# A change to a kernel

A Trainium2 kernel in raw Bass. Each change is traced through the code before it is run; then its result is given, and at the end why.

## The inputs

The reference program's inputs, by name, type and shape:

~~~text
x: float32 [1024, 512]
src: int32 [16384]
dst: int32 [16384]
edge_weight: float32 [16384]
L0_gnn_W: float32 [512, 512]
L0_gnn_bias: float32 [512]
L0_ffn_Wg: float32 [64, 512]
L0_ffn_bg: float32 [64]
L0_ffn_gamma: float32 [64, 512]
L0_ffn_beta: float32 [64, 512]
L0_ffn_W1: float32 [64, 512, 256]
L0_ffn_b1: float32 [64, 256]
L0_ffn_W3: float32 [64, 512, 256]
L0_ffn_b3: float32 [64, 256]
L0_ffn_W2: float32 [64, 256, 512]
L0_ffn_b2: float32 [64, 512]
L0_ffn_gs: float32 [512]
L0_ffn_bs: float32 [512]
L0_ffn_Ws1: float32 [512, 32]
L0_ffn_bs1: float32 [32]
L0_ffn_Ws3: float32 [512, 32]
L0_ffn_bs3: float32 [32]
L0_ffn_Ws2: float32 [32, 512]
L0_ffn_bs2: float32 [512]
~~~

## The kernel

This version passes the check below. Parts that the changes do not touch are left out, as marked.

~~~python
import numpy as np
import concourse.bass as bass
from concourse import mybir
from contextlib import ExitStack
N, D = 1024, 512
EDGES = 16384
EXPERTS, HID, HS = 64, 256, 32
EPS = 1e-5
P = 128
NB = N // P
DC = D // P
HC = HID // P
TILES = EDGES // P
WIN = 16
QUAD = 4
QUADS = TILES // QUAD
# ... lines 17 to 23 stand in the diff
LIST = 2 * N
CHUNKS = LIST // CAP
PAIRS = EXPERTS // 2
OVER = 2 * N // CAP
STEPS = N // P
REC = 2
RING = 8
SLOTS = RING // 2 + 2
XG, AHEAD = 4, 4
YS = 4
NOWHERE = 60000.0
def moe_gnn(nc, x, src, dst, ew, W, bias, Wg, bg, gamma, beta, W1, b1, W3, b3, W2, b2,
# ... lines 36 to 40 left out
    ds = bass.ds
    ctx = ExitStack()
    with ctx:
        def sb(name, shape, dt=f32):
            return ctx.enter_context(nc.sbuf_tensor(name, shape, dt))
        def sem(name):
            return ctx.enter_context(nc.semaphore(name))
        nx_rows = nc.dram_tensor("nx_rows", (N, D), f32).ap()
        slots = nc.dram_tensor("slots", (EXPERTS * LIST + P, REC), f32).ap()
        totals = nc.dram_tensor("totals", (2 * N, D), f32).ap()
        w13 = sb("w13", [P, RING, 2, DC, HID])
        w2 = sb("w2", [P, RING, HC, D])
        X = sb("X", [P, NB, D])
        A = sb("A", [P, (N + WIN) * 8])
        HW = sb("HW", [P, NB, D])
        GW = sb("GW", [P, DC, D])
        osl = sb("osl", [P, 2, 8, P])
        M = sb("M", [P, 2, QUAD, P])
        xh = sb("xh", [P, 2, D])
        xhT = sb("xhT", [P, 2, DC, P])
        AT = sb("AT", [P, 2, NB, P])
        eT = sb("eT", [P, 3, P])
        wrow = sb("wrow", [1, 2 * TILES + 2 * QUADS])
        neg_base = wrow[:, 0:TILES]
# ... lines 65 to 67 left out
        rounds_sb = sb("rounds_sb", [1, 2], i32)
        ident = sb("ident", [P, P])
        ones = sb("ones", [P, P])
        iota = sb("iota", [P, P])
# ... lines 72 to 76 left out
        gT = sb("gT", [P, DC, EXPERTS])
        bT = sb("bT", [P, DC, EXPERTS])
        b13T = sb("b13T", [P, 2, HC, EXPERTS])
# ... lines 80 to 83 left out
        raw_wg, raw_g, raw_b, raw_b13 = (w2[0:64, RING - 2 + i // 2, i % 2, :].rearrange("e (c d) -> e c d", c=DC) for i in range(4))
        edge_src, edge_dst = xhT[:, 0, 0, :].bitcast(i32), xhT[:, 0, 1, :].bitcast(i32)
        edge_w = xhT[:, 0, 2, :]
        d8 = xhT[:, 0, 3, :].bitcast(i32)
        shi = xhT[:, 1, 0, :].bitcast(i32)
        slo = xhT[:, 1, 1, :].bitcast(i32)
        key = xhT[:, 1, 2, :]
# ... lines 91 to 97 stand in the diff
        quad_max, sum_row = M[0:1, 1, 0, 0:QUADS], M[0:1, 1, 1, :]
        spread, over_most, reach, general = (M[0:1, 1, 2, i:i + 1] for i in range(4))
        reach_i = M[0:1, 1, 2, 4:5].bitcast(i32)
        biasB = M[:, 0, :, :].rearrange("p a b -> p (a b)")
        stackB = M[0:97, 1, :, :].rearrange("p a b -> p (a b)")
        route_buf = osl[:, :, :, :].rearrange("p a b c -> p (a b c)")
        nx = [route_buf[:, 512:1024], xh[:, 0, :]]
        tmp = route_buf[:, 1024:1536]
        nxT = [xhT[:, i, :, :] for i in range(2)]
# ... lines 107 to 118 left out
        before = GW[:, 0, 256:384]
        place = [a.rearrange("p (k n) -> p k n", k=2) for a in (GW[:, 0, 384:512], eT[:, 2, :])]
        value = [a.rearrange("p (k a e) -> p k a e", k=2, a=REC) for a in (
            route_buf[:, 256:512], eT[:, 0:2, :].rearrange("p a t -> p (a t)"))]
        other = route_buf[:, 1856:1920]
        shifted = stats[:, 0:NB * 2 * REC].rearrange("p (s k a) -> p s k a", k=2, a=REC)
        stackT = [GW[0:97, 2 + i // 4, 128 * (i % 4):128 * (i % 4) + 128] for i in range(NB)]
        SLOT_W = 2 * 2 * DC * HID
        SLOT = SLOT_W + 2 * HC * D
        in_A, in_HW, in_AT = A[:, 0:SLOT], HW[:, :, :].rearrange("p b d -> p (b d)"), AT[:, :, :, :].rearrange("p a k n -> p (a k n)")
        up_flat = [w13[:, 2 * v:2 * v + 2, :, :, :].rearrange("p e k c h -> p (e k c h)") for v in range(RING // 2)] + [
            in_A[:, 0:SLOT_W], in_HW]
        down_flat = [w2[:, 2 * v:2 * v + 2, :, :].rearrange("p e m d -> p (e m d)") for v in range(RING // 2)] + [
            in_A[:, SLOT_W:SLOT], in_AT]
        up_w = [a.rearrange("p (e k c h) -> p e k c h", e=2, k=2, c=DC) for a in up_flat]
        down_w = [a.rearrange("p (e m d) -> p e m d", e=2, m=HC) for a in down_flat]
        OS = PAIRS % SLOTS
        xg = [A[:, SLOT + 512 * i:SLOT + 512 * i + 512] for i in range(XG)]
        o = SLOT + 512 * XG
        TOK = A[:, o:o + PAIRS].bitcast(i32)
        DST = A[:, o + PAIRS:o + 2 * PAIRS].bitcast(i32)
# ... lines 140 to 152 left out
        first = tables[0:64, 2:4]
# ... lines 154 to 157 left out
        after = tables[0:64, 48:80]
# ... lines 159 to 173 left out
        rec = small[:, 192:192 + NB * 2 * REC].rearrange("p (s k a) -> p s k a", k=2, a=REC)
# ... lines 175 to 178 left out
        bank = [ctx.enter_context(nc.psum_tensor(f"bank{i}", [P, 512], f32)) for i in range(8)]
# ... lines 180 to 188 left out
        consts = sem("consts")
        sentinel_out = sem("sentinel_out")
# ... lines 191 to 194 left out
        edges_ready = sem("edges_ready")
        slo_ready, base_ready, base_ps = sem("slo_ready"), sem("base_ready"), sem("base_ps")
        raw_transposed = sem("raw_transposed")
# ... lines 198 to 203 left out
        xhT_ps = sem("xhT_ps")
        xhT_ready = sem("xhT_ready")
# ... lines 206 to 212 stand in the diff
        win_chain = sem("win_chain")
        at_ps = sem("at_ps")
# ... lines 215 to 251 left out
        W2v = W2.rearrange("e (p m) d -> p e (m d)", m=HC)
        block = ctx.enter_context(nc.Block())
        @block.sync
        def _(sp):
            edge_view = [a.rearrange("(t p) -> t p", p=P) for a in (dst, src, ew)]
            for to, a in zip((edge_dst, edge_src, edge_w), edge_view):
                sp.dma_start(to, a).then_inc(edges_in, 16)
# ... lines 259 to 265 left out
            for to, a in ((raw_wg, Wg), (raw_g, gamma), (raw_b, beta)):
                sp.dma_start(to, a.rearrange(v3, c=4)).then_inc(raw_in, 16)
            sp.dma_start(raw_b13[:, 0:2, :], b1.rearrange(v3, c=HC)).then_inc(raw_in, 16)
            sp.dma_start(raw_b13[:, 2:4, :], b3.rearrange(v3, c=HC)).then_inc(raw_in, 16)
# ... lines 270 to 272 left out
            sp.dma_start(bc[:, 64:96], bs1.partition_broadcast(P)).then_inc(small_in, 16)
            sp.dma_start(bc[:, 96:128], bs3.partition_broadcast(P)).then_inc(small_in, 16)
# ... lines 275 to 281 stand in the diff
                for k, W13v in enumerate((W1v, W3v)):
                    sp.dma_start(of_kind(up_flat[v], k), W13v[:, 2 * j:2 * j + 2, :]).then_inc(w13_in[v], 16)
            def load_down(j, v):
                sp.dma_start(down_flat[v].rearrange("p (e n) -> p e n", e=2), W2v[:, 2 * j:2 * j + 2, :]).then_inc(w2_in[v], 16)
            for v in range(RING // 2):
                if v == RING // 2 - 1:
                    sp.wait_ge(sentinel_out, 16)
                load_up(v, v)
                if v < RING // 2 - 1:
                    load_down(v, v)
            sp.wait_ge(edges_ready, 3)
            sp.dma_start(biasB, bias.partition_broadcast(P)).then_inc(late_in, 16)
            sp.dma_start(stackB[0:64, :], b2).then_inc(late_in, 16)
            sp.dma_start(stackB[64:96, :], Ws2).then_inc(late_in, 16)
            sp.dma_start(stackB[96:97, :], bs2.unsqueeze(0)).then_inc(late_in, 16)
            sp.wait_ge(raw_transposed, 2)
            load_down(RING // 2 - 1, RING // 2 - 1)
            lists = slots[0:EXPERTS * LIST, :].rearrange("(j h n) r -> j h (n r)", h=2, n=LIST)
            for s in range(NB):
                sp.wait_ge(nx_ready, s + 1)
                sp.dma_start(nx_rows[s * P:(s + 1) * P, :], nx[s % 2]).then_inc(nx_out[s % 2], 16)
                if s == NB - 4:
                    sp.wait_ge(at_ps, 2 * NB)
                    load_up(RING // 2, RING // 2)
                    load_down(RING // 2, RING // 2)
                if s == NB - 2:
                    for i in range(2):
                        sp.wait_ge(rec_out[i], 32 * ((DRAM_BLOCKS + 1 - i) // 2))
                    sp.dma_start(L, lists[:, :, 0:CAP * REC]).then_inc(list_in, 16)
                    sp.wait_ge(out_ps, NB)
                    load_up(RING // 2 + 1, RING // 2 + 1)
                    load_down(RING // 2 + 1, RING // 2 + 1)
            def load_over(t):
                at = sp.value_load(over_at[0:1, ds(t, 1)], min_val=0, max_val=EXPERTS * CHUNKS)
                sp.dma_start(over_list, slots[ds(at * CAP, P), :]).then_inc(over_in, 16)
            def load_over_up(t):
                e = sp.value_load(over_expert[0:1, ds(t, 1)], min_val=0, max_val=EXPERTS - 1)
                for k, W13v in enumerate((W1v, W3v)):
                    sp.dma_start(of_kind(up_flat[OS], k)[:, 0, :], W13v[:, ds(e, 1), :].rearrange("p a n -> p (a n)")).then_inc(w13_in[OS], 16)
            def load_over_down(t):
                e = sp.value_load(over_expert[0:1, ds(t, 1)], min_val=0, max_val=EXPERTS - 1)
                sp.dma_start(down_flat[OS].rearrange("p (e n) -> p e n", e=2)[:, 0, :],
                             W2v[:, ds(e, 1), :].rearrange("p a n -> p (a n)")).then_inc(w2_in[OS], 16)
# ... lines 325 to 340 left out
            R2 = sp.value_load(rounds_sb[0:1, 1:2], min_val=1, max_val=OVER)
# ... lines 342 to 361 left out
        def _(pool):
            g = nc.gpsimd
            g.memset(ones[:, :], 1.0).then_inc(consts, 1)
            pool.wait_ge(consts, 1)
            g.affine_select(out=ident[:, :], in_=ones[:, :], pattern=[[-1, P]], compare_op=ALU.is_equal,
                            fill=0.0, base=0, channel_multiplier=1).then_inc(consts, 1)
            g.iota(iota[:, :], pattern=[[1, P]], base=0, channel_multiplier=0,
                   allow_small_or_imprecise_dtypes=True).then_inc(consts, 1)
            g.iota(spare[:, :], pattern=[[1, 1]], base=N, channel_multiplier=1,
                   allow_small_or_imprecise_dtypes=True).then_inc(consts, 1)
            g.memset(mhalf[:, :], -0.5).then_inc(consts, 1)
            g.iota(rec[:, :, :, 0], pattern=[[P, NB], [0, 2]], base=0, channel_multiplier=1,
# ... lines 374 to 380 stand in the diff
                ins.then_inc(pool_chain, 1)
                pool.wait_ge(pool_chain, pool_n[0])
            def inverse_deviations(blocks, n):
                pool.wait_ge(stats_ready, n)
                c = slice(blocks[0], blocks[-1] + 1)
# ... lines 386 to 395 stand in the diff
                    if not first or h >= 2:
                        pool.wait_ge(m_pool, (half + (h - 1)) * 2)
                        hold(pool)
                    g.tensor_copy(keyw[h % 2], eT[:, 0:3:2, ds(j * 32 + 8 * h, 8)]).then_inc(key_copied, 1)
                    pool.wait_ge(key_copied, half + (h + 1))
                    for q in (2 * h, 2 * h + 1):
                        if first and q in (5, 7):
                            b = q - 3
                            inverse_deviations(range(b, b + 2), b // 2 + 2)
                        if not first or q >= 4:
                            pool.wait_ge(quad_done[q % 2], half + (q // 2 - 1))
                            hold(pool)
                        for k in range(pool_tiles(q, first)):
                            t = (q % 2) * QUAD + k
                            ins = g.tensor_scalar(Mq[q % 4][:, k, :], iota[:, :], keyw[h % 2][:, 0, t:t + 1], keyw[h % 2][:, 1, t:t + 1],
                                                  ALU.is_equal, ALU.mult)
                        ins.then_inc(m_pool, 1)
            pair(0, 0, True)
# ... lines 414 to 419 stand in the diff
                    hold(pool)
                    with pool.Fori(0, NB // 2) as j:
                        pair(r, j, False)
            pool.wait_ge(a_chain, R1 * QUADS + 4)
            hold(pool)
            pool.wait_ge(ws_in, 64)
            for c in range(DC):
                ins = g.tensor_scalar(Wsb[:, c, :], Ws[:, c, :], gs4[:, 1, c:c + 1], None, ALU.mult)
            ins.then_inc(wsb_ready, 1)
            pool.wait_ge(wsb_ready, 1)
            for c in range(DC):
                ins = g.tensor_scalar(Ws[:, c, :], Ws[:, c, :], gs4[:, 0, c:c + 1], None, ALU.mult)
            ins.then_inc(wsb_ready, 1)
            def scatter_records(s):
                pool.wait_ge(rec_ready, s + 1)
                if s == 0:
                    pool.wait_ge(sentinel_out, 16)
                    pool.wait_ge(consts, 8)
                for k in range(2):
                    g.indirect_dma_start(slots, bass.IndirectOffsetOnAxis(ap=slot[:, s, k:k + 1], axis=0),
                                         rec[:, s, k, :], None).then_inc(rec_out[s % 2], 16)
            pool.wait_ge(edges_ready, 3)
            link(g.affine_select(out=before, in_=ones[:, :], pattern=[[1, P]], compare_op=ALU.is_gt,
                                 fill=0.0, base=0, channel_multiplier=-1))
            pool.wait_ge(consts, 8)
            link(g.tensor_scalar(shifted, rec, NOWHERE, None, ALU.subtract))
            def deviations(s):
                pool.wait_ge(mv1_ready, s + 1)
                g.tensor_scalar(ve[:, s, 0:1], mv1[:, s, 1:2], 1.0 + EPS, EPS * EPS, ALU.mult, ALU.add)
                link(g.tensor_scalar(ve[:, s, 1:2], mv1[:, s, 1:2], EPS, None, ALU.add))
                link(g.tensor_tensor(rs[:, s, :], ve[:, s, :], mhalf[:, :], ALU.pow))
                g.tensor_scalar(nm[:, s:s + 1], mv1[:, s, 0:1], rs[:, s, 0:1], -1.0, ALU.mult, ALU.mult).then_inc(nm_ready, 1)
                link(g.tensor_tensor(ratio[:, s:s + 1], ve[:, s, 0:1], rs[:, s, 0:1], ALU.mult))
                g.tensor_tensor(ratio[:, s:s + 1], ratio[:, s:s + 1], rs[:, s, 1:2], ALU.mult).then_inc(ratio_ready, 1)
            def values(t):
# ... lines 455 to 458 left out
                g.tensor_tensor(value[i], oh[i].unsqueeze(2).broadcast_to([P, 2, REC, 64]),
                                shifted[:, t, :, :].unsqueeze(3).broadcast_to([P, 2, REC, 64]), ALU.mult).then_inc(value_ready, 1)
# ... lines 461 to 483 left out
            def gather(index, b):
                g.indirect_dma_start(xg[b], None, nx_rows, bass.IndirectOffsetOnAxis(ap=index, axis=0),
                                     bounds_check=N - 1, oob_is_err=False).then_inc(xg_in[b], 16)
            def scatter(index, b):
                g.indirect_dma_start(totals, bass.IndirectOffsetOnAxis(ap=index, axis=0), ysb[b], None,
                                     bounds_check=2 * N - 1, oob_is_err=False).then_inc(y_out[b], 16)
# ... lines 490 to 508 left out
            R2 = pool.value_load(rounds_sb[0:1, 1:2], min_val=1, max_val=OVER)
# ... lines 510 to 514 left out
                    pool.wait_ge(y_ready, t + (PAIRS + 1))
                    hold(pool)
                    scatter(over_idx[:, 1:2], 0)
# ... lines 518 to 532 stand in the diff
            def pair(j, first, last):
                half = j * 4
                for u in range(2):
                    if u:
# ... lines 537 to 559 stand in the diff
                        for h in range(4):
                            one_hots((r * (NB // 2) + j) * 4, j, h, False)
            def copy_a(s):
                if s >= 2:
                    act.wait_ge(out_ps, s - 1)
                for k in range(2):
                    act.wait_ge(at_ps, 2 * s + k + 1)
                    a.copy(AT[:, s % 2, 4 * k:4 * k + 4, :].rearrange("p k n -> p (k n)"),
                           bank[k][:, :]).then_inc(at_ready, 1)
            copy_a(0)
            for s in range(NB + 2):
                if s + 1 < NB:
                    copy_a(s + 1)
                if s == 0:
                    act.wait_ge(raw_transposed, 1)
                    a.copy(R[:, :, 0:64], bank[6][:, 0:256].rearrange("p (c e) -> p c e", c=DC)).then_inc(raw_evac, 1)
                    a.copy(gT[:, :, :].rearrange("p c e -> p (c e)"), bank[6][:, 256:512]).then_inc(raw_evac, 1)
                    act.wait_ge(raw_transposed, 2)
                    a.copy(bT[:, :, :].rearrange("p c e -> p (c e)"), bank[7][:, 0:256]).then_inc(raw_evac, 1)
                    a.copy(b13T[:, :, :, :].rearrange("p a m e -> p (a m e)"), bank[7][:, 256:512]).then_inc(raw_evac, 1)
                if s >= 2:
                    act.wait_ge(vr_ready, s - 1)
                    a.activation(er[:, 0:64], er[:, 0:64], ACT.Exp, scale=-1.0).then_inc(er_ready, 1)
                    act.wait_ge(vs_ready, s - 1)
                    a.activation(er[:, 64:96], er[:, 64:96], ACT.Exp, scale=-1.0).then_inc(es_ready, 1)
                if 1 <= s <= NB:
# ... lines 586 to 590 left out
                    a.activation(nx[t % 2], X[:, t, :], ACT.Identity, scale=rs[:, t, 0:1], bias=nm[:, t:t + 1]).then_inc(nx_ready, 1)
# ... lines 592 to 594 left out
                    a.copy(nxT[t % 2].rearrange("p c n -> p (c n)"), bank[6][:, :]).then_inc(nxT_ready, 1)
            def hidden(j, b):
                act.wait_ge(h_ps, j + 1)
                a.copy(hraw[b], bank[2 + b][:, :]).then_inc(h_copied, 1)
            def silu(j, b, column):
                act.wait_ge(hT_ps, j + 1)
                for m in range(HC):
                    for h in range(2):
                        ins = a.activation(sl[b][:, m, CAP * h:CAP * h + CAP],
                                           bank[4][:, m * P + CAP * h:m * P + CAP * h + CAP], ACT.Silu,
                                           bias=b13T[:, 0, m, column(h)])
                ins.then_inc(sl_ready, 1)
            def result(j, b, i):
                act.wait_ge(y_ps, j + 1)
                a.copy(ysb[i], bank[6 + b][:, :]).then_inc(y_ready, 1)
# ... lines 610 to 643 left out
        def _(dve):
# ... lines 645 to 654 left out
            def need(*marks):
                dve.wait_ge(dve_chain, max(marks))
            def mean_and_variance(blocks):
# ... lines 658 to 661 left out
                need(c_st)
# ... lines 663 to 665 left out
            v.memset(A[:, 0:A_DVE], 0.0).then_inc(a_chain, 2)
# ... lines 667 to 670 left out
            need(c_d8)
            mark(v.tensor_reduce(mn, d8, AX, ALU.min))
            mark(v.tensor_reduce(mx, d8, AX, ALU.max))
            need(c_hi)
            mark(v.tensor_tensor(key, d8, shi, ALU.add))
            need(c_lo)
            v.tensor_scalar(slof, slo, -1.0, None, ALU.mult).then_inc(edge_prepped, 1)
            for b in range(2, 4):
                c_clear = mark(v.memset(bank[b][:, 0:QW], 0.0))
# ... lines 680 to 682 left out
            of_quad = lambda a: a.unsqueeze(2).broadcast_to([1, QUADS, QUAD])
            mn_row, mx_row = lohi[:, 0, :], lohi[:, 1, :]
            c_row = mark(v.tensor_copy(lohi.rearrange("a b t -> a (b t)"), bank[1][0:1, 0:2 * P]))
            v.tensor_copy(eT[:, :, :].rearrange("p a t -> p (a t)"), bank[0][:, 0:3 * P]).then_inc(slo_ready, 1)
# ... lines 687 to 692 stand in the diff
            c_min = mark(v.tensor_reduce(quad_min, by_quad(mn_row), AX, ALU.min))
            c_max = mark(v.tensor_reduce(quad_max, by_quad(mx_row), AX, ALU.max))
            c_spr = mark(v.tensor_tensor(spread_row, mx_row, mn_row, ALU.subtract))
            need(c_min)
            c_over = mark(v.tensor_tensor(by_quad(over_row), by_quad(mn_row), of_quad(quad_min), ALU.subtract))
            need(c_max)
            c_sum = mark(v.tensor_tensor(quad_max, quad_max, quad_min, ALU.subtract))
            need(c_spr)
            c_s = mark(v.tensor_reduce(spread, spread_row, AX, ALU.max))
            need(c_over)
            c_o = mark(v.tensor_reduce(over_most, over_row, AX, ALU.max))
            need(c_sum)
            mark(v.tensor_reduce(reach, quad_max, AX, ALU.max))
            need(c_s, c_o)
            link(v.tensor_scalar(general, spread, float(TW), None, ALU.is_ge))
            link(v.scalar_tensor_tensor(general, over_most, float(QW - TW), general, ALU.is_gt, ALU.max))
            v.scalar_tensor_tensor(neg_base, over_row, general, mn_row, ALU.mult, ALU.subtract).then_inc(base_ready, 1)
            c_at = mark(v.tensor_scalar(quad_at, quad_min, float(TOP), None, ALU.min))
            c_re = mark(v.tensor_tensor(reach_i, reach, general, ALU.mult))
            need(c_at)
            dve.wait_ge(base_ready, 1)
            c_t = mark(v.scalar_tensor_tensor(by_quad(sum_row), by_quad(neg_base), -1.0, of_quad(quad_at), ALU.mult, ALU.subtract))
            need(c_re)
            link(v.tensor_scalar(reach_i, reach_i, 7, None, ALU.arith_shift_right))
            mark(v.tensor_scalar(rounds_sb[0:1, 0:1], reach_i, 1.0, None, ALU.add))
# ... lines 718 to 727 stand in the diff
                at = dve.value_load(quad_at[0:1, ds(j * 8 + q, 1)], min_val=0, max_val=TOP)
                to = A[:, ds(at, QW)]
                dve.wait_ge(a_chain, done * 2 + (q + 4))
                if not start:
# ... lines 732 to 742 stand in the diff
                    b = j * 2 + u
                    for k in range(pool_tiles(q, with_x and first), QUAD):
                        t = j * 32 + (QUAD * q + k)
                        ins = v.tensor_scalar(Mq[q % 4][:, k, :], iota[:, :], eT[:, 0, ds(t, 1)], eT[:, 2, ds(t, 1)],
# ... lines 747 to 763 stand in the diff
                    if with_x and first and q in (5, 6):
                        dve.wait_ge(rstd_ready, 3)
                        standard_rows(q - 3, q - 5)
                    if with_x and not first and not last and q % 4 == 1:
                        dve.wait_ge(rstd_ready, 5)
                        dve.wait_ge(xhT_ps, b + 1)
                        standard_rows(b + 2, u)
            def all_pairs(r, with_x):
                sum_pair(r, 0, with_x, True)
                with dve.Fori(1, NB // 2 - 1) as j:
                    sum_pair(r, j, with_x, False)
                sum_pair(r, NB // 2 - 1, with_x, False, True)
# ... lines 776 to 781 stand in the diff
                    w = dve.snap(r * 6)
                    v.tensor_scalar(eT[:, 0, :], eT[:, 0, :], float(P), None, ALU.subtract).then_inc(win_chain, 1)
                    v.tensor_scalar(neg_base, neg_base, float(TW), None, ALU.subtract).then_inc(win_chain, 1)
# ... lines 785 to 788 left out
                    v.scalar_tensor_tensor(by_quad(sum_row), by_quad(neg_base), -1.0, of_quad(quad_at),
                                           ALU.mult, ALU.subtract).then_inc(win_chain, 1)
                    dve.wait_ge(win_chain, w - 1)
                    v.tensor_scalar(tile_at, sum_row, float(QW - TW), None, ALU.min).then_inc(win_chain, 1)
# ... lines 793 to 795 left out
            dve.wait_ge(a_chain, R1 * QUADS + 4)
            dve.wait_ge(hw_ps, NB)
            link(v.memset(list_bank[:, 0:64], 0.0))
            v.memset(C, 0.0).then_inc(edges_ready, 1)
            dve.wait_ge(edges_ready, 2)
            for i in range(2):
                ins = v.memset(stack[i][:, 96:97], 1.0)
            ins.then_inc(edges_ready, 1)
# ... lines 804 to 812 left out
            def route(t):
# ... lines 814 to 816 left out
                link(v.scalar_tensor_tensor(vr[:, 0:64], route_bank[t][:, 0:64], ratio[:, t:t + 1], bc[:, 0:64], ALU.mult, ALU.add))
# ... lines 818 to 836 left out
                v.tensor_scalar(share[:, t, :], m8[:, 0:2], rsum, None, ALU.mult).then_inc(share_ready, 1)
# ... lines 838 to 840 left out
            def rank(t):
                i = t % 2
                dve.wait_ge(rank_ps, t + 1)
                for k in range(2):
                    c_pos = mark(v.tensor_tensor_reduce(out=picked[:, k, :], in0=oh[i][:, k, :], in1=rank_bank[:, P:P + 64],
                                                        scale=1.0, scalar=0.0, op0=ALU.mult, op1=ALU.add,
# ... lines 847 to 850 left out
                if t >= DRAM_BLOCKS:
                    v.tensor_tensor(place[i], iota[:, 0:64].unsqueeze(1).broadcast_to([P, 2, 64]),
                                    pos.unsqueeze(2).broadcast_to([P, 2, 64]), ALU.is_equal).then_inc(place_ready, 1)
                v.tensor_tensor(C, C, Mk[i], ALU.add).then_inc(c_ready, 1)
                v.scalar_tensor_tensor(slot[:, t, :], idf[i], float(LIST), pos, ALU.mult, ALU.add).then_inc(rec_ready, 1)
# ... lines 856 to 888 left out
            def over_table():
# ... lines 890 to 898 left out
                v.tensor_tensor(chunk, chunk, inside, ALU.mult).then_inc(chunk_ready, 1)
            def over_experts():
# ... lines 901 to 903 left out
                v.tensor_scalar(over_expert[0:1, :], over_expert[0:1, :], float(EXPERTS - 1), None, ALU.min).then_inc(tokens_ready, 1)
# ... lines 905 to 908 left out
            def rows(j, b):
                dve.wait_ge(xe_ps, j + 1)
                tokens = bank[b][:, :].rearrange("p (c h t) -> p c h t", c=DC, h=2)
                to = xe[b].rearrange("p c (h t) -> p c h t", h=2)
                link(v.tensor_tensor(to, tokens, gT[:, :, 2 * j:2 * j + 2].unsqueeze(3).broadcast_to([P, DC, 2, CAP]), ALU.mult))
                v.tensor_tensor(to, to, bT[:, :, 2 * j:2 * j + 2].unsqueeze(3).broadcast_to([P, DC, 2, CAP]), ALU.add).then_inc(xe_ready, 1)
# ... lines 915 to 939 left out
            to = xe[0].rearrange("p c (h t) -> p c h t", h=2)
# ... lines 941 to 974 left out
            R2 = dve.value_load(rounds_sb[0:1, 1:2], min_val=1, max_val=OVER)
# ... lines 976 to 984 left out
            for s in range(NB):
                dve.wait_ge(back_in[s], 16)
                link(v.scalar_tensor_tensor(X[:, s, :], back[s][:, 0, :], share[:, s, 1:2], X[:, s, :], ALU.mult, ALU.add))
                v.scalar_tensor_tensor(X[:, s, :], back[s][:, 1, :], share[:, s, 0:1], X[:, s, :], ALU.mult, ALU.add).then_inc(x_final, 1)
        @block.tensor
        def _(pe):
            t = nc.tensor
            pe.wait_ge(consts, 5)
            def keep_busy(spare_bank, n):
                for i in range(n):
                    t.transpose(spare_bank[:, (i % DC) * P:(i % DC + 1) * P], ident[:, :], ident[:, :])
            keep_busy(bank[7], 14)
            pe.wait_ge(edge_prepped, 1)
            t.transpose(bank[0][:, 0:P], key, ident[:, :])
            t.transpose(bank[0][:, P:2 * P], slof, ident[:, :])
# ... lines 1000 to 1006 stand in the diff
                    ins = t.transpose(bank[4 + u][:, c * P:(c + 1) * P], xh[:, u, c:c + DC * (P - 1) + 1:DC], ident[:, :])
                ins.then_inc(xhT_ps, 1)
            def x_product(g, u):
                pe.wait_ge(gw_in, 16)
                pe.wait_ge(xhT_ready, g + 1)
# ... lines 1012 to 1027 stand in the diff
                for u in range(2):
                    if with_x and not (first and u == 0):
                        x_product(j * 2 + u, u)
# ... lines 1031 to 1041 stand in the diff
                        for k in range(QUAD):
                            ins = t.matmul(bank[q % 4][:, ds(at[k], TW)], osl[:, (q // 2) % 2, (q % 2) * QUAD + k, :],
                                           Mq[q % 4][:, k, :], start=False, stop=(k == QUAD - 1), skip_group_check=True)
                        ins.then_inc(quad_done[q % 2], 1)
            pair(0, 0, True, first=True)
            with pe.Fori(1, NB // 2 - 1) as j:
                pair(0, j, True)
            pair(0, NB // 2 - 1, True, last=True)
# ... lines 1050 to 1068 stand in the diff
                    hold(pe)
                    with pe.Fori(0, NB // 2) as j:
                        pair(r, j, False)
            pe.wait_ge(a_chain, R1 * QUADS + 4)
            hold(pe)
            A3 = A[:, :].rearrange("p (n s) -> p n s", s=8)
# ... lines 1075 to 1099 left out
            def route(b):
                pe.wait_ge(nxT_ready, b + 1)
                if b == 0:
                    pe.wait_ge(edges_ready, 3)
# ... lines 1104 to 1110 left out
            def rank(b):
# ... lines 1112 to 1117 left out
                t.matmul(rank_bank[:, P:P + 64], ones[:, :], C, start=False, stop=True).then_inc(rank_ps, 1)
# ... lines 1119 to 1128 left out
            def transpose_list():
                pe.wait_ge(list_in, 16)
                for a in range(REC):
                    t.matmul(list_bank[:, PAIRS * a:PAIRS * a + PAIRS], Lflat[:, a:a + REC * (P - 1) + 1:REC], ident[0:PAIRS, 0:PAIRS],
# ... lines 1133 to 1139 left out
            def shared(b):
# ... lines 1141 to 1144 left out
                    pe.wait_ge(vs_ready, NB - 1)
                if b >= LATE:
# ... lines 1147 to 1152 stand in the diff
                for c in range(DC):
                    ins = t.matmul(bank[7][:, 0:64], ones[:, :], Wsb[:, c, :], start=(c == 0), stop=(c == DC - 1))
# ... lines 1155 to 1190 left out
            t.matmul(list_bank[0:64, 128:129], C, ones[:, 0:1], start=True, stop=True).then_inc(count_ps, 1)
# ... lines 1192 to 1195 left out
            def up(b, v, first=False):
                for c in range(DC):
                    if first and c == DC // 2:
# ... lines 1199 to 1207 left out
            def over_down(j, b):
                pe.wait_ge(hT_ready, j + 1)
                for m in range(HC):
                    ins = t.matmul(bank[6 + b][:, :], hT[b][:, m, :], down_w[OS][:, 0, m, :], start=(m == 0), stop=(m == HC - 1))
                ins.then_inc(y_ps, 1)
            def turn_hidden(j, b):
                pe.wait_ge(h_copied, j + 1)
                for i in range(2 * HC):
                    at = HID * (i // HC) + i % HC
                    ins = t.transpose(bank[4][:, i * P:(i + 1) * P], hraw[b][:, at:at + HC * (P - 1) + 1:HC], ident[:, :])
                ins.then_inc(hT_ps, 1)
            def down(j, b, v):
                pe.wait_ge(hT_ready, j + 1)
                for m in range(HC):
                    for h in range(2):
                        ins = t.matmul(bank[6 + b][CAP * h:CAP * h + CAP, :], hT[b][:, m, CAP * h:CAP * h + CAP],
                                       down_w[v][:, h, m, :], start=(m == 0), stop=(m == HC - 1))
                ins.then_inc(y_ps, 1)
            def down_of(j):
                if j >= 2:
                    pe.wait_ge(y_ready, j - 1)
                pe.wait_ge(w2_in[j % SLOTS], 16 * (j // SLOTS + 1) if j < PAIRS else 16 * (PAIRS // SLOTS) + 16)
                if j < PAIRS:
                    down(j, j % 2, j % SLOTS)
# ... lines 1232 to 1238 stand in the diff
            pe.wait_ge(z_added, 3)
            t.matmul(bank[5][0:64, 0:1], before[0:64, 0:64], extra, start=True, stop=True)
            t.matmul(bank[5][0:64, 1:2], ones[0:64, 0:64], extra, start=True, stop=True).then_inc(first_ps, 1)
            for j in range(PAIRS + 1):
# ... lines 1243 to 1254 left out
                if j == PAIRS:
                    pe.wait_ge(z_added, NB)
                    keep_busy(bank[5], 8)
# ... lines 1258 to 1264 left out
                if j == 0:
                    pe.wait_ge(chunk_ready, 1)
                    t.matmul(bank[5][0:1, 2:2 + OVER], ones[0:64, 0:1], chunk, start=True, stop=True).then_inc(chunk_ps, 1)
# ... lines 1268 to 1317 left out
~~~

## The check

Each version is built for the chip and then run in the instruction-level simulator with its race detector on. The run must end, and the outputs must be finite and agree with the reference within bounds. A version can fail by a data race, a semaphore race, a deadlock, NaN or inf, wrong values, a read of memory that it has not written, or a refusal by the build. The simulator fills memory that was never written with NaN and refuses most reads of bytes that still belong to an earlier tile. The race detector takes semaphore waits and drains, with what follows from them, as order. Queue order serves between TensorE's matmuls and transposes, except in the row-tile case below; on another engine it does not order a compute instruction's write after an earlier compute instruction's read, whatever the distance. It also counts as data races, when nothing orders them, two engines on one PSUM bank and 32-partition quadrant, reads included; two matmuls from different row tiles of one tiling mode into one bank and quadrant; and two Pool instructions in which different Q7 cores both read or both write the same 16 partitions, the cores being counted from each operand's start partition. A wait on an engine's compute instruction covers its earlier compute instructions. Most reads of SBUF or PSUM bytes last written under another tensor's name are refused, padding included.

## Change 1, to the kernel above

~~~diff
--- before.py
+++ after.py
@@ -17,7 +17,9 @@
 SPAN = 48
 TW, QW = WIN * 8, SPAN * 8
 TOP = (N + WIN) * 8 - QW
-A_DVE, A_POOL = 2400, 5300
+A_DVE = 2400
+SENT, SENT_W = 5, 410
+OSL_A = 6
 def pool_tiles(q, first):
     return 2 if q % QUAD and not (first and q < QUAD) else 1
 CAP = 64
@@ -91,7 +93,7 @@
         slof = xhT[:, 1, 3, :]
         Ws = R[:, :, 64:128]
         Wsb = eT[:, 0:2, :].rearrange("p a n -> p (a n)").rearrange("p (c n) -> p c n", c=DC)
-        sentinel = w13[:, RING - 2:RING, :, :, :].rearrange("p e k c h -> p (e k c h)")[:, 0:(EXPERTS * LIST + P) * REC // P]
+        sentinel = w13[:, RING - 2:RING, :, :, :].rearrange("p e k c h -> p (e k c h)")[:, 0:SENT_W]
         Mq = [M[:, 0, :, :], M[:, 1, :, :], AT[:, 0, 0:4, :], AT[:, 0, 4:8, :]]
         lohi = M[0:1, 0, 0:2, :]
         over_row, spread_row = M[0:1, 0, 2, :], M[0:1, 0, 3, :]
@@ -206,7 +208,7 @@
         hw_ps = sem("hw_ps")
         hw_ready = sem("hw_ready")
         key_copied, osl_chain, m_pool = sem("key_copied"), sem("osl_chain"), sem("m_pool")
-        osl_ready = sem("osl_ready")
+        osl_ready, osl_pair = sem("osl_ready"), sem("osl_pair")
         m_ready = sem("m_ready")
         quad_done = [sem("first_quad_done"), sem("second_quad_done")]
         a_chain, zeroed = sem("a_chain"), sem("zeroed")
@@ -275,7 +277,8 @@
             sp.dma_start(Ws[:, :, 0:32], Ws1.rearrange("(p c) n -> p c n", c=DC)).then_inc(ws_in, 16)
             sp.dma_start(Ws[:, :, 32:64], Ws3.rearrange("(p c) n -> p c n", c=DC)).then_inc(ws_in, 16)
             sp.wait_ge(consts, 8)
-            sp.dma_start(slots.rearrange("(p n) r -> p (n r)", p=P), sentinel).then_inc(sentinel_out, 16)
+            sp.dma_start(slots.rearrange("(p s n) r -> p s (n r)", p=P, s=SENT),
+                         sentinel.unsqueeze(1).broadcast_to([P, SENT, SENT_W])).then_inc(sentinel_out, 16)
             def of_kind(a, k):
                 return a.rearrange("p (e k n) -> p e k n", e=2, k=2)[:, :, k, :]
             def load_up(j, v):
@@ -374,7 +377,7 @@
                    allow_small_or_imprecise_dtypes=True).then_inc(consts, 1)
             g.iota(rec[:, :, :, 1], pattern=[[P, NB], [N, 2]], base=0, channel_multiplier=1,
                    allow_small_or_imprecise_dtypes=True).then_inc(consts, 1)
-            g.memset(A[:, A_DVE:A_POOL], 0.0).then_inc(a_chain, 1)
+            g.memset(sentinel, NOWHERE).then_inc(consts, 1)
             pool_n = [0]
             def link(ins):
                 pool_n[0] += 1
@@ -386,10 +389,8 @@
                 link(g.tensor_scalar(var_eps[:, c], mv[:, c, 1], EPS, None, ALU.add))
                 g.tensor_tensor(rstd[:, c], var_eps[:, c], mhalf[:, 0:1].broadcast_to([P, len(blocks)]), ALU.pow).then_inc(rstd_ready, 1)
             inverse_deviations(range(0, 1), 1)
-            g.memset(sentinel, NOWHERE).then_inc(consts, 1)
             inverse_deviations(range(1, 2), 2)
             pool.wait_ge(edges_ready, 1)
-            R1 = pool.value_load(rounds_sb[0:1, 0:1], min_val=1, max_val=N // WIN)
             def pair(r, j, first):
                 half = (r * (NB // 2) + j) * 4
                 for h in range(4):
@@ -414,6 +415,7 @@
             inverse_deviations(range(6, NB), 5)
             with pool.Fori(1, NB // 2) as j:
                 pair(0, j, False)
+            R1 = pool.value_load(rounds_sb[0:1, 0:1], min_val=1, max_val=N // WIN)
             with pool.If(R1 > 1):
                 with pool.Fori(1, R1) as r:
                     pool.wait_ge(win_chain, r * 6)
@@ -518,15 +520,18 @@
         @block.scalar
         def _(act):
             a = nc.scalar
-            a.memzero(A[:, A_POOL:]).then_inc(a_chain, 1)
+            a.memzero(A[:, A_DVE:]).then_inc(a_chain, 2)
             def one_hots(half, j, h, first):
                 if not first or h >= 2:
                     act.wait_ge(quad_done[1], half + (h - 1))
-                for k in range(8):
+                for k in range(OSL_A):
                     ins = a.activation(osl[:, h % 2, k, :], iota[:, :], ACT.Abs, bias=eT[:, 1, ds(j * 32 + 8 * h + k, 1)])
                 ins.then_inc(osl_chain, 1)
                 act.wait_ge(osl_chain, half + (h + 1))
-                a.activation(osl[:, h % 2, :, :], osl[:, h % 2, :, :], ACT.Relu, scale=-1.0, bias=1.0).then_inc(osl_ready, 1)
+                a.activation(osl[:, h % 2, 0:OSL_A, :], osl[:, h % 2, 0:OSL_A, :], ACT.Relu, scale=-1.0, bias=1.0).then_inc(osl_ready, 1)
+            def x_transposed(g, u):
+                act.wait_ge(xhT_ps, g + 1)
+                a.copy(xhT[:, u, :, :].rearrange("p c n -> p (c n)"), bank[4 + u][:, :]).then_inc(xhT_ready, 1)
             def x_times_w(g, u):
                 act.wait_ge(hw_ps, g + 1)
                 a.copy(HW[:, ds(g, 1), :].rearrange("p a n -> p (a n)"), bank[6 + u][:, :]).then_inc(hw_ready, 1)
@@ -537,23 +542,24 @@
                         one_hots(half, j, 2, False)
                     one_hots(half, j, 2 * u + 1, first)
                     x_times_w(j * 2 + u, u)
+                    if not (last and u):
+                        x_transposed(j * 2 + u + 1, 1 - u)
                 if not last:
                     one_hots(half + 4, j + 1, 0, False)
             act.wait_ge(slo_ready, 1)
-            for k in range(8):
+            for k in range(OSL_A):
                 ins = a.activation(osl[:, 0, k, :], iota[:, :], ACT.Abs, bias=eT[:, 1, k:k + 1])
-                if k == 3:
-                    act.wait_ge(xhT_ps, 1)
-                    a.copy(xhT[:, 0, :, :].rearrange("p c n -> p (c n)"), bank[4][:, :]).then_inc(xhT_ready, 1)
+                if k == 2:
+                    x_transposed(0, 0)
             ins.then_inc(osl_chain, 1)
             act.wait_ge(osl_chain, 1)
-            a.activation(osl[:, 0, :, :], osl[:, 0, :, :], ACT.Relu, scale=-1.0, bias=1.0).then_inc(osl_ready, 1)
-            act.wait_ge(edges_ready, 1)
-            R1 = act.value_load(rounds_sb[0:1, 0:1], min_val=1, max_val=N // WIN)
+            a.activation(osl[:, 0, 0:OSL_A, :], osl[:, 0, 0:OSL_A, :], ACT.Relu, scale=-1.0, bias=1.0).then_inc(osl_ready, 1)
             pair(0, True, False)
             with act.Fori(1, NB // 2 - 1) as j:
                 pair(j, False, False)
             pair(NB // 2 - 1, False, True)
+            act.wait_ge(edges_ready, 1)
+            R1 = act.value_load(rounds_sb[0:1, 0:1], min_val=1, max_val=N // WIN)
             with act.If(R1 > 1):
                 with act.Fori(1, R1) as r:
                     with act.Fori(0, NB // 2) as j:
@@ -687,6 +693,10 @@
             def standard_rows(b, u):
                 v.tensor_scalar(xh[:, u, :], X[:, ds(b, 1), :].rearrange("p a n -> p (a n)"),
                                 mv[:, ds(b, 1), 0], rstd[:, ds(b, 1)], ALU.subtract, ALU.mult).then_inc(xh_ready, 1)
+            def low_pair(j, h):
+                v.scalar_tensor_tensor(osl[:, h % 2, OSL_A:8, :], iota[:, :].unsqueeze(1).broadcast_to([P, 8 - OSL_A, P]), -1.0,
+                                       eT[:, 1, ds(j * 32 + 8 * h + OSL_A, 8 - OSL_A)].unsqueeze(2).broadcast_to([P, 8 - OSL_A, P]),
+                                       ALU.mult, ALU.is_equal).then_inc(osl_pair, 1)
             dve.wait_ge(rstd_ready, 1)
             standard_rows(0, 0)
             need(c_row)
@@ -718,10 +728,14 @@
             link(v.tensor_scalar(tile_at, sum_row, float(QW - TW), None, ALU.min))
             mean_and_variance(range(1, 2))
             dve.wait_ge(slo_ready, 1)
+            need(c_clear)
+            v.memset(bank[0][:, 0:QW], 0.0).then_inc(zeroed, 1)
+            for h in range(2):
+                low_pair(0, h)
             dve.wait_ge(base_ps, 1)
             v.tensor_tensor(eT[:, 0, :], eT[:, 0, :], bank[1][:, 384:512], ALU.add).then_inc(edges_ready, 1)
+            v.memset(bank[1][:, 0:QW], 0.0).then_inc(zeroed, 3)
             dve.wait_ge(edges_ready, 1)
-            R1 = dve.value_load(rounds_sb[0:1, 0:1], min_val=1, max_val=N // WIN)
             BEHIND = 3
             def sums(r, j, q, start=False):
                 done = dve.snap((r * (NB // 2) + j) * 4)
@@ -732,11 +746,6 @@
                     v.memset(bank[(q - 1) % 4][:, 0:QW], 0.0).then_inc(zeroed, 1)
                 dve.wait_ge(quad_done[q % 2], done + (q // 2 + 1))
                 v.tensor_tensor(to, to, bank[q % 4][:, 0:QW], ALU.add).then_inc(a_chain, 1)
-            def transposed_rows(b, u):
-                dve.wait_ge(xhT_ps, b + 1)
-                if not isinstance(b, int) or b > 1:
-                    dve.wait_ge(hw_ps, b - 1)
-                v.tensor_copy(xhT[:, u, :, :].rearrange("p c n -> p (c n)"), bank[4 + u][:, :]).then_inc(xhT_ready, 1)
             def sum_pair(r, j, with_x, first, last=False):
                 for q in range(8):
                     u = q // 4
@@ -747,17 +756,14 @@
                                               ALU.is_equal, ALU.mult)
                     ins.then_inc(m_ready, 1)
                     if with_x and first and q == 0:
-                        need(c_clear)
-                        v.memset(bank[0][:, 0:QW], 0.0).then_inc(zeroed, 1)
-                        v.memset(bank[1][:, 0:QW], 0.0).then_inc(zeroed, 3)
                         dve.wait_ge(rstd_ready, 2)
                         standard_rows(1, 1)
                     if q >= BEHIND:
                         sums(r, j, q - BEHIND, with_x and first and q == BEHIND)
                     elif not first:
                         sums(r, j - 1, q - BEHIND + 8)
-                    if with_x and q % 4 == 3 and not (last and u):
-                        transposed_rows(b + 1, 1 - u)
+                    if q % 2 == 0 and not (with_x and first and q < 4):
+                        low_pair(j, q // 2)
                     if with_x and first and q in (3, 4, 6):
                         c = {3: 2, 4: 4, 6: 6}[q]
                         mean_and_variance(range(c, c + 2))
@@ -776,6 +782,7 @@
                 for q in range(8 - BEHIND, 8):
                     sums(r, NB // 2 - 1, q)
             all_pairs(0, True)
+            R1 = dve.value_load(rounds_sb[0:1, 0:1], min_val=1, max_val=N // WIN)
             more = dve.snap(R1)
             with dve.If(more > 1):
                 with dve.Fori(1, R1) as r:
@@ -1000,7 +1007,7 @@
             t.transpose(bank[0][:, 2 * P:3 * P], edge_w, ident[:, :])
             t.matmul(bank[1][0:1, 0:P], mn, ident[:, :], start=True, stop=True)
             t.matmul(bank[1][0:1, P:2 * P], mx, ident[:, :], start=True, stop=True).then_inc(edges_transposed, 1)
-            keep_busy(bank[7], 6)
+            keep_busy(bank[7], 8)
             def x_rows(g, u):
                 pe.wait_ge(xh_ready, g + 1)
                 for c in range(DC):
@@ -1012,16 +1019,15 @@
                 if not isinstance(g, int) or g > 1:
                     pe.wait_ge(hw_ready, g - 1)
                 for c in range(DC):
+                    if isinstance(g, int) and g == 0 and c == DC // 2:
+                        pe.wait_ge(base_ready, 1)
+                        t.matmul(bank[1][:, 384:512], ones[0:1, :], neg_base, start=True, stop=True).then_inc(base_ps, 1)
                     ins = t.matmul(bank[6 + u][:, :], xhT[:, u, c, :], GW[:, c, :], start=(c == 0), stop=(c == DC - 1))
                 ins.then_inc(hw_ps, 1)
             x_rows(0, 0)
-            keep_busy(bank[7], 4)
-            pe.wait_ge(base_ready, 1)
-            t.matmul(bank[1][:, 384:512], ones[0:1, :], neg_base, start=True, stop=True).then_inc(base_ps, 1)
             x_product(0, 0)
             x_rows(1, 1)
             pe.wait_ge(edges_ready, 1)
-            R1 = pe.value_load(rounds_sb[0:1, 0:1], min_val=1, max_val=N // WIN)
             def pair(r, j, with_x, first=False, last=False):
                 half = pe.snap((r * (NB // 2) + j) * 4)
                 quad = pe.snap(half * 2)
@@ -1031,11 +1037,12 @@
                         if not (last and u):
                             x_rows(j * 2 + u + 1, 1 - u)
                     for q in range(4 * u, 4 * u + 4):
-                        if q % 2 == 0:
-                            pe.wait_ge(osl_ready, half + (q // 2 + 1))
                         _, at = nc.values_load_multi_w_load_instructions(
                             tile_at[0:1, ds(j * 32 + QUAD * q, QUAD)], engines=[mybir.EngineType.PE],
                             min_val=0, max_val=QW - TW, skip_runtime_bounds_check_because="DVE bounded them by min, and a tile's window starts after its quad's")
+                        if q % 2 == 0:
+                            pe.wait_ge(osl_ready, half + (q // 2 + 1))
+                            pe.wait_ge(osl_pair, half + (q // 2 + 1))
                         pe.wait_ge(m_pool, quad + (q + 1))
                         pe.wait_ge(m_ready, quad + (q + 1))
                         pe.wait_ge(zeroed, quad + (q + 1))
@@ -1050,19 +1057,22 @@
             pe.wait_ge(raw_in, 80)
             pe.wait_ge(hw_ready, NB)
             id64 = ident[0:64, 0:64]
-            for i, raw in enumerate((raw_wg, raw_g, raw_b)):
-                flat = raw.rearrange("e c d -> e (c d)")
-                for c in range(DC):
-                    ins = t.transpose(bank[6 + i // 2][:, (i % 2) * 256 + 64 * c:(i % 2) * 256 + 64 * c + 64],
-                                      flat[:, c:c + DC * (P - 1) + 1:DC], id64)
-                if i == 1:
-                    ins.then_inc(raw_transposed, 1)
+            def gate_rows(rows, to):
+                for i, flat in enumerate(rows):
+                    n = flat.shape[1] // P
+                    for c in range(n):
+                        ins = t.transpose(to[:, 64 * n * i + 64 * c:64 * n * i + 64 * c + 64], flat[:, c:c + n * (P - 1) + 1:n], id64)
+                return ins
+            wg_g = [raw.rearrange("e c d -> e (c d)") for raw in (raw_wg, raw_g)]
+            b_b13 = [raw.rearrange("e c d -> e (c d)") for raw in (raw_b, raw_b13[:, 0:HC, :], raw_b13[:, HC:2 * HC, :])]
+            gate_rows(wg_g, bank[6]).then_inc(raw_transposed, 1)
             for i in range(2):
                 flat = raw_b13[:, HC * i:HC * i + HC, :].rearrange("e c d -> e (c d)")
                 for m in range(HC):
                     c = HC * i + m
                     ins = t.transpose(bank[7][:, 256 + 64 * c:320 + 64 * c], flat[:, m:m + HC * (P - 1) + 1:HC], id64)
             ins.then_inc(raw_transposed, 1)
+            R1 = pe.value_load(rounds_sb[0:1, 0:1], min_val=1, max_val=N // WIN)
             with pe.If(R1 > 1):
                 with pe.Fori(1, R1) as r:
                     pe.wait_ge(win_chain, r * 6)
@@ -1147,6 +1157,8 @@
                     pe.wait_ge(z_added, b)
                 t.matmul(z_bank[b][:, :], stackT[b], stackB, start=True, stop=True).then_inc(z_ps, 1)
             transpose_a(0)
+            gate_rows(b_b13[0:1], bank[7])
+            gate_rows(b_b13[1:3], bank[7][:, 256:512]).then_inc(raw_transposed, 1)
             def shared_bias():
                 pe.wait_ge(wsb_ready, 1)
                 pe.wait_ge(raw_evac, 4)
@@ -1232,7 +1244,7 @@
                 else:
                     over_down(j, j % 2)
             pe.wait_ge(vs_ready, NB)
-            keep_busy(bank[0], 20)
+            keep_busy(bank[0], 28)
             pe.wait_ge(xg_in[0], 16)
             turn_rows(0, 0)
             pe.wait_ge(extra_ready, 1)
~~~

### Trace

1. Hunks in diff order.
   - Constants: `A_POOL` goes; `SENT, SENT_W = 5, 410` and `OSL_A = 6` arrive.
   - `sentinel` shrinks to 410 columns, and its DMA repeats it 5 times.
   - A semaphore `osl_pair` is added.
   - Pool: the A memset goes, the sentinel memset moves earlier, and the R1 load moves later.
   - ACT: it zeroes A from 2400, builds 6 one-hots per half, takes over the xhT copies through `x_transposed`, and loads R1 later.
   - DVE: `low_pair` writes `osl[:, h % 2, 6:8, :]`, the bank 0 and 1 memsets move, `transposed_rows` goes, and R1 loads later.
   - PE: keep_busy counts change, the base matmul moves inside `x_product(0, 0)`, and osl waits move after register loads and gain `osl_pair`.
   - PE gate transposes: `gate_rows` covers Wg and gamma into bank 6; beta, b1 and b3 go to bank 7 after `transpose_a(0)`; the old loop over `raw_b13` stays.

2. Does the repeated sentinel fill exactly `slots`? There are 64*2048+128 = 131200 rows, or 1025 per partition. Split by s=5 that is n=205, and 205*2 = 410 floats = SENT_W. Only the source repeats. The consts increments are ones, ident, iota, spare, mhalf, two rec iotas, then sentinel: 8. `sp.wait_ge(consts, 8)` still covers the memset, so this closes.

3. Is `a_chain` still 4 at the start? DVE adds 2 for columns 0:2400 and ACT adds 2 for 2400 onward. The first sum (q=0) waits for 0+0+4 = 4, which only both memsets together can reach. The whole of A is covered.

4. Does `low_pair` produce the right values? `slof` is -slo, so eT[:,1] holds -slo. iota*-1 is_equal -slo gives 1 where they match, the same result as Relu(1-|iota-slo|) for integers. It follows `dve.wait_ge(slo_ready, 1)`. Operands are all SBUF, shaped [P,2,128].

5. Can `low_pair` overwrite osl rows that PE still reads?
   - j=0, q=4 (h=2, half 0): `sums(…, 1)` waits for quad_done[1] >= 1, so quads 0 and 1 are finished.
   - j=3, q=0: sums(2, 5) waits for quad 5 of the previous pair, which is h=2 and the last reader of half 0. At q=2, sums(2, 7) covers h=3.
   - Last trip, q=6 (h=3): sums(3) covers quad 3, the h=1 reader.
   - Counts: 2 before the pair plus q=4 and 6 make 4 for j=0, and every later pair adds 4. PE asks half+h+1.
   - A later window round starts after all sums of the previous round.

   The supply never needs the quad that PE is waiting to start, so there is no cycle.

6. The moved memsets: bank 0 comes after slo_ready (its reader has finished) and `need(c_clear)`. Bank 1 columns 0:384 were read by c_row, for which `need(c_row)` stands earlier. PE's write to 384:512 is held by `base_ps`. zeroed still totals 1+3 = 4.

7. The removed DVE copy took a `hw_ps` b-1 wait with it. In ACT, `x_times_w(g, u)` waits for hw_ps g+1 before `x_transposed(g+1, 1-u)`, and the last reader of xhT[1-u] was product g-1. For g=0, 4 and 7: product 1's copy follows hw_ps 1; copy 5 follows hw_ps 5; none follows g=7. Is PE's supply circular? x_rows(g+1) is issued before the quads and the next product, and PE gives hw_ps g+1 without needing copy g+1. It is not circular. The base matmul in mid-product waits only on DVE's base chain, which needs nothing from that product.

8. R1 loads: `rounds_sb` is written before edges_ready. Pool and PE passed that wait earlier, ACT takes it just before its load, and DVE incremented and waited on it itself. The loads are no less ordered than before.

9. Now the gate transposes. PE issues `gate_rows(wg_g, bank[6]).then_inc(raw_transposed, 1)`, giving 1. The context loop then transposes b1 and b3 and ends in `ins.then_inc(raw_transposed, 1)`, giving 2. At this point beta (`raw_b`) has not been read by any transpose. Only after the window If, the a_chain wait and `transpose_a(0)` does `gate_rows(b_b13[0:1], bank[7])` run, then b13 again with a third increment. Who waits for 3? The printed waits are sync's `sp.wait_ge(raw_transposed, 2)` and ACT's `raw_transposed, 2`.

10. Sync side: after edges_ready 3 and raw_transposed 2 it issues `load_down(3, 3)`, writing down_flat[3] = w2[:, 6:8]. `raw_b` (i=2) is w2[0:64, 7, 0, :], and raw_b13 (i=3) is w2[0:64, 7, 1, :]. PE's late transposes read exactly those bytes.
    - Does edges_ready 3 order PE's late reads? Its increments are DVE's. The third comes after DVE's own a_chain and `hw_ps, NB` waits, and hw_ps NB belongs to a PE product before all gate transposes.
    - Could the late_in DMAs help? Sync does not wait for anything from PE between them.

    So PE's reads of w2 rows 6:8 and sync's DMA write have no order. The Trainium skill says order for a DMA comes from semaphore waits made before issue, and the count of 2 precedes these reads.

11. ACT side: bT is copied from bank[7][:, 0:256] after raw_transposed 2 and the at_ps waits of copy_a(0) and copy_a(1). If transpose_a(1) is issued after the late transposes, `at_ps` 4 incidentally orders this read; those lines are left out. It does not rescue the w2 conflict, since sync's at_ps wait appears only later, at s == NB - 4, after load_down(3, 3).

12. Could step 10 be a semaphore race instead? All three raw_transposed increments come from PE in order, and the wait for 2 is met by the second only. The values are probably right in a lucky timing, as PE may finish before the DMA lands, but the detector records the missing order. If the weights land first, beta is wrong.

13. Forecast: the certain fault is the unordered pair on w2[:, 6:8], PE transposes of `raw_b` and `raw_b13` against the expert weight load. It exists on every schedule, and the other places traced close. A data race should be reported.

Verdict before the run: it fails with a data race (chance of passing: 4 in 100).

### Result

The version failed with a data race.

~~~text
RaceCondition: Single-core race (core 0)
WRITE(w2) without proper synchronization with prior op READ(w2) which is PE instruction #245, but this WRITE is only synchronized with PE instructions through #232. The current op is SDMA packets on HWDGE queue of SP (qSPDynamicHW) engines 0,1,2,3,4,5,6,7,8,9,10,11,12,13,14,15 (#37 on engine 0).
Prior Instruction I-6623 :  PE Matmult out=[dt.float32@bank7_set+256:[[512, 128], [1, 64]]] in=[dt.float32@ident_set:[[128, 64], [1, 64]], dt.float32@w2_set+7680:[[8192, 64], [2, 128]]] start_tensor_calc=True stop_tensor_calc=True is_transpose=True tile_size=(64, 128) tile_position=(0, 0) 
Current Instruction I-93 :  SP DMACopy wait:S[raw_transposed]>=2 out=[dt.float32@w2_set+6144:[[8192, 128], [1024, 2], [1, 1024]]] in=[dt.float32@in_L0_ffn_W2_dram_set+786432:[[1024, 128], [131072, 2], [1, 1024]]] queue=qSPDynamicHW mode=Copy oob_is_err=True cce_op=AluOpType.bypass single_packet=False ant_dge_precooked=True  update:S[w2_in3]+=16
~~~

## Trying a fix

Steps 9 and 10 found this fault. The message's READ at `w2_set+7680`, PE #245, is the late b1 transpose into `bank7_set+256`; SP's WRITE from `w2_set+6144` waits only for `raw_transposed` 2, covering PE through #232, where the retained `raw_b13` loop ends. Removing that duplicate makes the late increment the second.

~~~diff
--- before.py
+++ after.py
@@ -1067,10 +1067,4 @@
             b_b13 = [raw.rearrange("e c d -> e (c d)") for raw in (raw_b, raw_b13[:, 0:HC, :], raw_b13[:, HC:2 * HC, :])]
             gate_rows(wg_g, bank[6]).then_inc(raw_transposed, 1)
-            for i in range(2):
-                flat = raw_b13[:, HC * i:HC * i + HC, :].rearrange("e c d -> e (c d)")
-                for m in range(HC):
-                    c = HC * i + m
-                    ins = t.transpose(bank[7][:, 256 + 64 * c:320 + 64 * c], flat[:, m:m + HC * (P - 1) + 1:HC], id64)
-            ins.then_inc(raw_transposed, 1)
             R1 = pe.value_load(rounds_sb[0:1, 0:1], min_val=1, max_val=N // WIN)
             with pe.If(R1 > 1):
~~~

With the old loop gone, `raw_transposed` reaches 2 only after beta, b1 and b3 are transposed, so the existing waits on SP and ACT cover the `w2` reads and the bank 7 writes. `gate_rows` fills the same columns. The late transposes wait for nothing from SP or ACT beyond what precedes `transpose_a(0)`, so no cycle shows. The remaining risk is a second fault in the moved memsets, `low_pair` or left-out bank 7 users. Chance of passing: 88 in 100.

The patched version passed the check.

The run confirms that the leftover loop's increment was the fault; the patched version was not run on a chip. The patch cures it: the second `raw_transposed` increment now follows the late `gate_rows` reads, and nothing beyond a duplicate b1 and b3 transpose is given up. SP's `load_down(3, 3)` can therefore be issued only after those reads. The lines of `transpose_a(0)` are left out, so that no cycle arises there rests on the run and not on the printed lines. The moved memsets, `low_pair` and the other hunks passed only together, so no run proves one alone.

## Why change 1 failed

The deciding rule comes from the code and the message: a wait orders only what precedes the increment that meets it. Before the change, the loop over `raw_b13` ended after every raw read, so its increment, the second, covered them all. A chip could be harmed, since the Trainium skill has waits made by the issuing engine before dispatch; if the weights land first, beta, b1 and b3 are transposed from W2 data (not run).

The trace in hindsight. Steps 9 and 10 decided it. Step 10 is false in "PE's reads of w2 rows 6:8": the late reads touch index 7 only (elements 7168 to 8191); index 6 holds Wg and gamma, whose reads precede count 1. The write does span 6:8, so step 13's "unordered pair on w2[:, 6:8]" overstates the overlap likewise. Step 6 is also false in "Bank 1 columns 0:384 were read by c_row": `c_row` copies `bank[1][0:1, 0:2 * P]`, columns 0:256, while the memset clears 0:384; the earlier `need(c_row)` covers that read, so this slip alone does not undo the closure. Step 9's list of printed waits is incomplete: ACT also waits for `raw_transposed` 1, before it copies bank 6, which does not alter the finding. Step 11's ordering of ACT's bT copy rested on left-out lines; the race does not test it, and the patched version puts count 2 after those transposes. The patched version keeps the rest of the change, so its pass supports the closures of steps 2 to 8 under the checker.

To carry over. When work signalled by a semaphore count is moved later, recount the increments: either the old one goes, or the waits rise to count the new one, unless something else orders that work before what the waits guard. The count that a writer waits for must be reached only after the last read of the bytes it overwrites, unless something else orders that read before the write.
